# A change to a kernel

A Trainium2 kernel in raw Bass. Each change is traced through the code before it is run; then its result is given, and at the end why.

## The inputs

The reference program's inputs, by name, type and shape:

~~~text
L0_attn_X: float32 [1, 4096, 256]
L0_attn_Wq: float32 [256, 256]
L0_attn_bq: float32 [256]
L0_attn_Wk: float32 [256, 256]
L0_attn_bk: float32 [256]
L0_attn_Wv: float32 [256, 256]
L0_attn_bv: float32 [256]
L0_ffn_wqkv: float32 [2, 256, 1536]
L0_ffn_q_scale: float32 [2, 64]
L0_ffn_k_scale: float32 [2, 64]
L0_ffn_wo: float32 [2, 512, 256]
L0_ffn_ln_g: float32 [2, 256]
L0_ffn_ln_b: float32 [2, 256]
L0_ffn_w1: float32 [2, 256, 1364]
L0_ffn_b1: float32 [2, 1364]
L0_ffn_w2: float32 [2, 682, 256]
L0_ffn_b2: float32 [2, 256]
L0_c: float32 [1, 256]
L0_wmod: float32 [256, 1536]
L1_attn_W_Q: float32 [256, 256]
L1_attn_W_K: float32 [256, 256]
L1_attn_W_V: float32 [256, 256]
L1_attn_W_O: float32 [256, 256]
L1_ffn_gate_w: float32 [256, 8]
L1_ffn_w1: float32 [8, 256, 1024]
L1_ffn_w2: float32 [8, 1024, 256]
L1_c: float32 [1, 256]
L1_wmod: float32 [256, 1536]
~~~

## The kernel

This version passes the check below. Parts that the changes do not touch are left out, as marked.

~~~python
import math
from contextlib import ExitStack, contextmanager
import numpy as np
import concourse.bass as bass
from concourse import mybir
F32 = mybir.dt.float32
F16 = mybir.dt.float16
BF16 = mybir.dt.bfloat16
I32 = mybir.dt.int32
U32 = mybir.dt.uint32
ACT = mybir.ActivationFunctionType
ALU = mybir.AluOpType
AX = mybir.AxisListType
P = 128
N = 4096
# ... lines 16 to 18 left out
CHUNK = 512
# ... lines 20 to 23 left out
DEPTH, HEADS, DH, WINDOW = 2, 8, 64, 128
INNER = HEADS * DH
# ... lines 26 to 78 left out
def statistics_on_vector(dve, m, b, s):
    even, odd, sq_even, sq_odd = m.six[:, :, 1], m.six[:, :, 4], m.six[:, :, 2], m.six[:, :, 5]
    dve.tensor_tensor(b.half_gap[:, :], even, odd, ALU.subtract).then_inc(s["moments"], 1)
# ... lines 82 to 154 left out
def statistics_of_part(dve, m, b, s, n):
# ... lines 156 to 158 left out
    dve.tensor_tensor(b.half_gap[:, part], even, odd, ALU.subtract).then_inc(s["moments"], 1)
# ... lines 160 to 215 left out
def attention0_projections(nc, m, a):
    with ExitStack() as ctx:
# ... lines 218 to 221 left out
        bcol = {n: sb(f"b{n}", [P, KD]) for n in "qk"}
# ... lines 223 to 226 left out
        with stage(nc, "a0", "w_in", "normed", "turned", "ht", "mm", "high", "ev", "v", "v_high", "v_low") as (block, s):
            @block.sync
            def _(sp):
                for n in "qkv":
                    sp.dma_start(w[n][:, :, :], a[f"W{n}"].rearrange("(k p) e -> p k e", p=P)).then_inc(s["w_in"], 16)
                for n in "qk":
# ... lines 233 to 236 left out
            def _(dve):
                credit(dve, s["normed"], s["ev"], s["v"])
                def norm(c, u):
                    need(dve, s["turned"], KD * (c - 1))
                    for j in range(TPC):
                        t = c * TPC + j
                        n = dve.tensor_scalar(normed[:, u, j:j + 1, :], m.x[:, bass.ts(t, 1), :], m.mean[:, bass.ts(t, 1)],
                                              m.rstd[:, bass.ts(t, 1)], ALU.subtract, ALU.mult)
                    n.then_inc(s["normed"], 1)
                def outputs(c, u):
                    dve.wait_ge(s["w_in"], 16 * LOADS)
                    for n in range(2 * KD):
                        need(dve, s["high"], 2 * KD * c + n + 1)
                        to, b = (m.qt, bcol["q"]) if n < KD else (m.kt, bcol["k"])
                        dve.scalar_tensor_tensor(to[:, n % KD, 1, bass.ts(c, CHUNK)], m.ps[:, 2 + n, :], b[:, n % KD:n % KD + 1],
                                                 to[:, n % KD, 0, bass.ts(c, CHUNK)], ALU.add, ALU.subtract).then_inc(s["ev"], 1)
# ... lines 253 to 261 left out
                def high(c, u):
                    act.wait_ge(s["w_in"], 16 * LOADS)
                    for n in range(2 * KD):
                        need(act, s["mm"], 6 * c + n + 1)
                        to, b = (m.qt, bcol["q"]) if n < KD else (m.kt, bcol["k"])
                        act.activation(to[:, n % KD, 0, bass.ts(c, CHUNK)], m.ps[:, 2 + n, :], ACT.Identity,
                                       bias=b[:, n % KD:n % KD + 1]).then_inc(s["high"], 1)
                    for b in range(2):
                        need(act, s["v"], 2 * c + b + 1)
                        act.copy(m.v[:, bass.ts(c * 2 + b, 2), 0:D], v[:, b, :, :]).then_inc(s["v_high"], 1)
# ... lines 272 to 279 left out
            def _(pool):
                credit(pool, s["v_low"])
                pool.memset(m.v[:, :, D:D + V_ONES], 1.0)
                def low(c, u):
                    for b in range(2):
                        need(pool, s["v_high"], 2 * c + b + 1)
                        pool.tensor_tensor(m.v[:, bass.ts(c * 2 + b, 2), D + V_ONES:], v[:, b, :, :], m.v[:, bass.ts(c * 2 + b, 2), 0:D],
                                           ALU.subtract).then_inc(s["v_low"], 1)
                in_pairs(pool, CHUNKS, low)
            @block.tensor
            def _(pe):
# ... lines 291 to 298 left out
                def products(c, u):
                    pe.wait_ge(s["w_in"], 16 * LOADS)
                    need(pe, s["ht"], KD * (c + 1))
                    for n in range(2 * KD):
                        need(pe, s["ev"], 2 * KD * (c - 1) + n + 1)
                        o = n % KD
                        for k in range(KD):
                            mm = pe.matmul(m.ps[:, 2 + n, :], w["qk"[n // KD]][:, k, o * P:(o + 1) * P], ht[:, u, k, :],
# ... lines 307 to 323 left out
        self.layer, self.to, self.at, self.width, self.loads = layer, to, at, width, loads
# ... lines 325 to 343 left out
        to = whole[:, 0:2 * D].rearrange("p (k e) -> p k e", k=2)
# ... lines 345 to 356 left out
        to = whole[:, 0:PIECE].rearrange("p (k e) -> p k e", k=tiles)
# ... lines 358 to 360 left out
def attention0(nc, m, f):
    Q = 2 * P
# ... lines 363 to 365 left out
    RING, PARTS, SCORE_BANKS = 24, 4, 3
    OUT, TOP = 3, 7
    WIDE = D + V_ONES
    def after(eng, sem, n):
        if n > 0:
            eng.wait_ge(sem, n)
    with ExitStack() as ctx:
# ... lines 373 to 375 left out
        parts = sb("parts", [P, PARTS, 2, 2, Q], F16)
# ... lines 377 to 387 left out
        with stage(nc, "s0", "w_whole", "w_scaled", "w_high", "w_low", "w_free", "w_out", "ones", "scored", "copied", "max", "merged", "turned", "top", "lowered", "diagonal", "spread", "shift", "less", "exp", "high", "low", "pv",
                   "recip", "gated", "x") as (block, s):
            @block.gpsimd
            def _(pool):
                pool.memset(ones[:, :], 1.0).then_inc(s["ones"], 1)
                def split_piece(n):
# ... lines 394 to 400 left out
                    pool.tensor_tensor(split[:, 1, 0:width], whole[:, 0:width], split[:, 0, 0:width], ALU.subtract).then_inc(s["w_low"], 1)
# ... lines 402 to 423 left out
            def _(pe):
# ... lines 425 to 445 left out
                def weigh(n):
# ... lines 447 to 450 left out
                    for u in range(2):
                        out = m.ps[:, OUT + 2 * (b % 2) + u, :]
                        for t in range(2):
                            high, low = (parts[:, n % PARTS, part, t, u * P:(u + 1) * P] for part in range(2))
# ... lines 455 to 470 left out
            def _(act):
# ... lines 472 to 475 left out
                def take_shift(b):
                    act.wait_ge(s["spread"], b + 1)
                    after(act, s["less"], KEY_PAIRS * (b - 1))
                    act.copy(shift[:, b % 2, :], m.ps[:, TOP, Q:2 * Q]).then_inc(s["shift"], 1)
                def soften(n):
# ... lines 481 to 485 left out
                    act.copy(parts[:, n % PARTS, 0, :, :], now).then_inc(s["high"], 1)
                for n in range(STEPS + SOFT):
                    if n < STEPS:
                        copy(n)
                    if n % KEY_PAIRS == 2 and KEY_PAIRS < n <= STEPS + 2:
                        take_shift(n // KEY_PAIRS - 1)
# ... lines 492 to 494 left out
            def _(dve):
                def less(n):
# ... lines 497 to 499 left out
                    dve.tensor_tensor(now, now, shift[:, b % 2, :].unsqueeze(1).broadcast_to([P, 2, Q]), ALU.subtract).then_inc(s["less"], 1)
                def low(n):
                    dve.wait_ge(s["high"], n + 1)
                    dve.tensor_tensor(parts[:, n % PARTS, 1, :, :], ring[:, n % RING, :, :], parts[:, n % PARTS, 0, :, :],
                                      ALU.subtract).then_inc(s["low"], 1)
# ... lines 505 to 567 left out
def transformer_input(nc, m, f, next_c, next_wmod):
    NEG = -1e30
    FIRST, SLOTS = TPC, 3
    GATES_AFTER = 6
    with ExitStack() as ctx:
# ... lines 573 to 578 left out
        with stage(nc, "y0", "table_in", "attention_in", "zeroed", "selected", "spread", "minus", "normed", "scaled", "y", "rows_out", *MODULATION, *STATISTICS) as (block, s):
            parts = slice(0, FIRST), slice(FIRST, TILES)
# ... lines 581 to 608 left out
            def _(dve):
                statistics_on_vector(dve, m, b, s)
                replicate_on_vector(dve, b, s)
                for n, part in enumerate(parts):
# ... lines 613 to 623 left out
            def _(pool):
# ... lines 625 to 629 left out
                for part in parts:
# ... lines 631 to 647 left out
ROW_STATISTICS = "moments", "half", "shifted", "sums", "var", "rstd", "back"
EARLY_TILES = 24
ROW_PARTS = (0, EARLY_TILES), (EARLY_TILES, TILES)
def half_rows_on_vector(dve, m, s, n):
# ... lines 652 to 654 left out
    dve.tensor_tensor(gap, even, odd, ALU.subtract).then_inc(s["moments"], 1)
# ... lines 656 to 669 left out
def rows_on_vector(dve, m, s, n):
# ... lines 671 to 675 left out
    dve.tensor_tensor(mean, first, second, ALU.add).then_inc(s["sums"], 1)
    dve.tensor_tensor(gap, first, second, ALU.subtract).then_inc(s["sums"], 1)
    dve.tensor_tensor(rstd, m.sq[:, 0, part], m.moved[:, 1, part], ALU.add).then_inc(s["sums"], 1)
    dve.wait_ge(s["sums"], 3)
    dve.tensor_scalar(mean, mean, 0.5, None, ALU.mult).then_inc(s["sums"], 1)
    dve.tensor_scalar(rstd, rstd, 1.0 / D, LN_EPS, ALU.mult, ALU.add).then_inc(s["sums"], 1)
    dve.scalar_tensor_tensor(gap, gap, 0.25, gap, ALU.mult, ALU.mult).then_inc(s["sums"], 1)
    dve.wait_ge(s["sums"], 6)
# ... lines 684 to 701 left out
    for to, name in ((b.lng, "ln_g"), (b.lnb, "ln_b")):
# ... lines 703 to 708 left out
def local_attention(nc, m, b, f, layer):
    SCALE = 64.0
    TERMS = (0, 0), (0, 1), (1, 0)
    QK = 2 * INNER
    PAIRS = HEADS // 2
    ROUNDS = 2
    RING, SLOTS, EDGE = 6, 3, 16
    Q_BANK, K_BANK, V_BANK, FOUND, SCORE, OUT = 0, 1, 2, 3, 5, 7
# ... lines 717 to 722 left out
    with ExitStack() as ctx:
# ... lines 724 to 731 left out
        squares = sb("squares", [P, QK])
        straight = sb("straight", [P, 2, QK])
# ... lines 734 to 736 left out
        parts = sb("parts", [P, 2, 2, 2, INNER], F16)
# ... lines 738 to 748 left out
        def exists(w):
            return 0 <= w < TILES
# ... lines 751 to 753 left out
        def after(eng, sem, n):
            if n > 0:
                eng.wait_ge(sem, n)
# ... lines 757 to 760 left out
        with stage(nc, f"la{layer}", "mlp_in", "six", *ROW_STATISTICS, "consts", "y_high", "y_low", "y_even", "y_odd", "edge", "qk_mm", "v_mm", "table_even", "table_odd", "cs", "squares", "summed", "ss", "rnorm",
                   "rot", "added", "qk", "high", "low", "q_even", "q_odd", "k_even", "k_odd", "q_next", "k_before", "found", "top", "shift", "shift_t", "rows_even", "rows_odd",
# ... lines 763 to 765 left out
                if w >= 0:
                    eng.wait_ge(sems[w % 2], 16 * (w // 2 + 1))
            def rows_landed(eng, w):
                eng.wait_ge(rows_in[w % 2], 16 * (2 * (w // 2 + 1) - (w % 2 == 0)))
            @block.sync
            def _(sp):
                sp.wait_ge(s["consts"], 1)
                def turn_shift(w):
                    sp.wait_ge(s["shift"], w + 1)
                    sp.dma_start_transpose(shift_t[:, w % 2, :], shift[:, w % 2, :]).then_inc(s["shift_t"], 16)
                def turn_k(w):
                    sp.wait_ge(s["low"], w + 1)
                    after(sp, s["score"], ROUNDS * (w - SLOTS + 1))
                    after(sp, s["k_before"], w - SLOTS + 1)
                    sp.dma_start_transpose(kt[:, w % SLOTS, :, :, 1, :].rearrange("p a g t -> p (a g) t"),
                                           parts[:, w % 2, 1, :, :].rearrange("p a e -> p (a e)")).then_inc(k_in[w % 2], 16)
                def turn_q(w):
                    sp.dma_start_transpose(qt[:, w % SLOTS, :, :, 0, :].rearrange("p a g t -> p (a g) t"),
                                           parts[:, w % 2, 0, :, :].rearrange("p a e -> p (a e)")).then_inc(q_in[w % 2], 16)
                def place_shift(w):
                    sp.wait_ge(s["shift_t"], 16 * (w + 1))
                    after(sp, s["score"], ROUNDS * (w - 1))
                    for b in range(2):
                        if exists(w - b):
                            sp.dma_start(m.band[0:1, (w - b) % 2, :, b, :], shift_t[0:HEADS, w % 2, :]).then_inc(rows_in[w % 2], 16)
                def turn_y(w):
                    sp.wait_ge(s["y_low"], w + 1)
                    after(sp, s["v_mm"], w - RING + 2)
                    if w % RING == RING - 1:
                        after(sp, s["edge"], w // RING)
                    at = EDGE + w % RING * P
                    sp.dma_start_transpose(yt[:, :, :, at:at + P].rearrange("p a k t -> p (a k) t"),
                                           y_parts[:, w % 2, :, :].rearrange("p a d -> p (a d)")).then_inc(y_in[w % 2], 16)
                def load_table(w):
# ... lines 800 to 807 stand in the diff
                        turn_k(i + 2)
                        turn_q(i + 2)
                    if exists(i + 1):
                        place_shift(i + 1)
                    if exists(i + 6):
                        turn_y(i + 6)
                    if i == LOAD:
                        load_mlp(sp, m, b, f, layer, s["mlp_in"])
                    if i == DOWN:
                        move_down(sp, m, s, 0)
                    if i == UP:
                        move_up(sp, m, s, 0)
                run(step)
                sp.wait_ge(s["mlp_in"], 16 * MLP_LOADS)
                sp.wait_ge(s["back"], 32)
            @block.gpsimd
            def _(pool):
                pool.memset(yt[:, :, 1, EDGE - 1:EDGE], 0.0)
                pool.memset(shift[:, :, :], 0.0)
                pool.memset(ones[:, :], 1.0)
                pool.memset(m.moved[:, :, :], 0.0)
                pool.memset(m.next[:, :, :], 0.0)
                pool.memset(b.b1[:, :, MLP_TILES - 1:MLP_TILES], 0.0)
                pool.tensor_scalar(gain_rot[:, :, 0, :], gain[:, :, 1, :], -1.0, None, ALU.mult)
                pool.tensor_copy(gain_rot[:, :, 1, :], gain[:, :, 0, :]).then_inc(s["consts"], 1)
                pool.wait_ge(s["consts"], 1)
                def normalise(w):
                    pool.wait_ge(s["rnorm"], w + 1)
                    pool.wait_ge(s["added"], w + 1)
                    whole = straight[:, w % 2, :].rearrange("p (h d) -> p h d", d=DH)
                    pool.tensor_tensor(whole, whole, rnorm[:, :].unsqueeze(2).broadcast_to([P, 2 * HEADS, DH]), ALU.mult).then_inc(s["qk"], 1)
                def low_o(w):
                    pool.wait_ge(s["ot_high"], w + 1)
                    pool.tensor_tensor(ot[:, 1, :, :].rearrange("p g t -> p (g t)"), o[:, :, :].rearrange("p r t -> p (r t)"),
                                       ot[:, 0, :, :].rearrange("p g t -> p (g t)"), ALU.subtract).then_inc(s["ot_low"], 1)
                def tables(w):
                    landed(pool, table_in, w)
                    after(pool, s["rot"], w - 1)
                    for n, g in ((0, gain), (1, gain_rot)):
                        t = pool.tensor_tensor(cs[:, w % 2, n, :].rearrange("p (q h d) -> p q h d", q=2, h=2),
                                               table[:, w % 2, 2 * n:2 * n + 2, :]
                                               .unsqueeze(2).broadcast_to([P, 2, 2, HALF]), g[:, :, :, :], ALU.mult)
                    t.then_inc(s["cs"], 1)
                def edge(w):
                    landed(pool, y_in, w - 1)
                    pool.wait_ge(s["v_mm"], w - RING + 1)
                    last = EDGE + RING * P - 1
                    pool.tensor_copy(yt[:, :, 1, EDGE - 1:EDGE], yt[:, :, 1, last:last + 1]).then_inc(s["edge"], 1)
                def low_y(w):
                    pool.wait_ge(s["y_high"], w + 1)
                    pool.tensor_tensor(y_parts[:, w % 2, 1, :], m.y[:, w, :], y_parts[:, w % 2, 0, :], ALU.subtract).then_inc(s["y_low"], 1)
                def add(w):
                    pool.wait_ge(s["rot"], w + 1)
                    pool.tensor_tensor(straight[:, w % 2, :], straight[:, w % 2, :], crossed[:, :], ALU.add).then_inc(s["added"], 1)
                def norms(w):
# ... lines 863 to 880 stand in the diff
            @block.tensor
            def _(pe):
                pe.wait_ge(s["consts"], 1)
                def find(w, r):
                    if r == 0:
                        landed(pe, q_in, w)
                        landed(pe, k_in, w)
                        after(pe, s["k_before"], w)
                    after(pe, s["top"], ROUNDS * w + r)
                    first = 0 if w else 1
                    for g in range(2):
                        for h in range(2):
                            mm = pe.matmul(m.ps[:, FOUND + h, g * 2 * P + first * P:(g + 1) * 2 * P],
                                           qt[rows(h), w % SLOTS, 0, 2 * r + g, 0, :],
                                           kt[rows(h), w % SLOTS, 0, 2 * r + g, first:2, :].rearrange("p b k -> p (b k)"),
                                           start=True, stop=True, skip_group_check=True)
                    mm.then_inc(s["found"], 1)
                def score(w, r):
                    rows_landed(pe, w)
                    blocks = 1
                    if exists(w + 1):
                        blocks = 2
                        rows_landed(pe, w + 1)
                        pe.wait_ge(s["q_next"], w + 1)
                    after(pe, s["exp"], ROUNDS * w + r)
                    for b in range(blocks):
                        for h in range(2):
                            out = m.ps[:, SCORE + h, :].rearrange("p (g b q) -> p g b q", g=2, b=2)[:, :, b, :]
                            first = head(r, h, 0)
                            pe.matmul(out, m.spread[:, b, :], m.band[:, w % 2, first:first + 2, b, :], start=(b == 0), stop=False, skip_group_check=True)
                    for g in range(2):
                        for i, (own, key) in enumerate(TERMS):
                            for h in range(2):
                                mm = pe.matmul(m.ps[:, SCORE + h, g * 2 * P:(g * 2 + blocks) * P], kt[rows(h), w % SLOTS, key, 2 * r + g, 1, :],
# ... lines 915 to 980 left out
            def _(act):
# ... lines 982 to 989 left out
                        act.activation(weights[:, w % 2, r, :, :, 0, :],
                                       m.ps[:, SCORE:SCORE + 2, :].rearrange("p h (g b q) -> p h g b q", g=2, b=2)[:, :, :, 0, :],
                                       ACT.Exp, scale=SOFTEN).then_inc(s["exp"], 1)
                def queries_for_before(w):
                    landed(act, q_in, w)
                    after(act, s["score"], ROUNDS * (w - SLOTS))
                    act.activation(qt[:, (w - 1) % SLOTS, :, :, 1, :], qt[:, w % SLOTS, :, :, 0, :], ACT.Copy, scale=m.rebase[:, w:w + 1]).then_inc(s["q_next"], 1)
                def keys_before(w):
                    landed(act, k_in, w - 1)
                    after(act, s["found"], ROUNDS * (w - SLOTS + 1))
                    act.activation(kt[:, w % SLOTS, :, :, 0, :], kt[:, (w - 1) % SLOTS, :, :, 1, :], ACT.Copy, scale=m.rebase[:, w:w + 1]).then_inc(s["k_before"], 1)
                def high_o(w):
                    act.wait_ge(s["o"], ROUNDS * (w + 1))
                    after(act, s["proj"], w)
                    act.copy(ot[:, 0, :, :].rearrange("p g t -> p (g t)"), o[:, :, :].rearrange("p r t -> p (r t)")).then_inc(s["ot_high"], 1)
                def high(w):
                    act.wait_ge(s["qk"], w + 1)
                    landed(act, q_in, w - 2)
                    landed(act, k_in, w - 2)
                    act.copy(parts[:, w % 2, :, 0, :], straight[:, w % 2, :].rearrange("p (n e) -> p n e", n=2)).then_inc(s["high"], 1)
                def square(w):
                    act.wait_ge(s["qk_mm"], 2 * w + 2)
                    after(act, s["summed"], w)
                    act.activation(squares[:, :], m.ps[:, Q_BANK:K_BANK + 1, :].rearrange("p b e -> p (b e)"), ACT.Square).then_inc(s["squares"], 1)
                def take_v(w):
                    act.wait_ge(s["v_mm"], w + 1)
                    after(act, s["pv"], ROUNDS * (w - SLOTS + 2))
                    act.activation(v[:, w % SLOTS, :], m.ps[:, V_BANK, :], ACT.Copy, scale=1 / SCALE).then_inc(s["v"], 1)
                def take_shift(w):
                    act.wait_ge(s["top"], ROUNDS * (w + 1))
                    after(act, s["shift_t"], 16 * (w - 1))
                    act.activation(shift[:, w % 2, 0:HEADS], top[:, w % 2, :], ACT.Copy, scale=-1.0).then_inc(s["shift"], 1)
                def high_y(w):
# ... lines 1023 to 1048 stand in the diff
                dve.wait_ge(s["consts"], 1)
                def find(w, r):
                    dve.wait_ge(s["found"], ROUNDS * w + r + 1)
                    after(dve, s["top"], ROUNDS * w + r)
                    after(dve, s["shift"], w - 1)
                    first = 0 if w else P
                    for g in range(2):
                        for h in range(2):
                            n = head(r, h, g)
                            t = dve.tensor_tensor_reduce(masked[:, h, g, first:2 * P], m.ps[:, FOUND + h, g * 2 * P + first:(g + 1) * 2 * P], near[:, first:2 * P],
                                                         1.0, -3e38, ALU.add, ALU.max, top[:, w % 2, n:n + 1])
# ... lines 1060 to 1067 stand in the diff
                    after(dve, s["added"], w)
                    after(dve, s["low"], w - 1)
                    qk = m.ps[:, Q_BANK:K_BANK + 1, :].rearrange("p b (h d) -> p b h d", d=DH)
                    to = straight[:, w % 2, :].rearrange("p (b h d) -> p b h d", b=2, d=DH)
                    to_crossed = crossed[:, :].rearrange("p (b h d) -> p b h d", b=2, d=DH)
                    cos, sin = (cs[:, w % 2, n, :].rearrange("p (b d) -> p b d", b=2).unsqueeze(2) for n in range(2))
                    dve.tensor_tensor(to, qk, cos.broadcast_to([P, 2, HEADS, DH]), ALU.mult)
                    for half in range(2):
                        here, there = slice(half * HALF, (half + 1) * HALF), slice((1 - half) * HALF, (2 - half) * HALF)
                        t = dve.tensor_tensor(to_crossed[:, :, :, here], qk[:, :, :, there],
                                              sin[:, :, :, here].broadcast_to([P, 2, HEADS, HALF]), ALU.mult)
                    t.then_inc(s["rot"], 1)
                def sums(w):
                    after(dve, s["rnorm"], w)
                    dve.tensor_reduce(ss[:, :], squares[:, :].rearrange("p (h d) -> p h d", d=DH), AX.X, ALU.add).then_inc(s["summed"], 1)
                    dve.wait_ge(s["summed"], w + 1)
                    dve.tensor_scalar(ss[:, :], ss[:, :], 1e-24 * SCALE ** 2, None, ALU.max).then_inc(s["ss"], 1)
                def divide(w, r):
                    dve.wait_ge(s["pv"], ROUNDS * w + r + 1)
                    after(dve, s["ot_low"], w)
                    dve.reciprocal(rtotal[:, :], m.ps[:, OUT, 2 * P:3 * P]).then_inc(s["recip"], 1)
                    dve.wait_ge(s["recip"], ROUNDS * w + r + 1)
                    dve.tensor_tensor(o[:, r, :].rearrange("p (d q) -> p d q", d=2), m.ps[:, OUT, 0:2 * P].rearrange("p (d q) -> p d q", d=2),
                                      rtotal[:, :].unsqueeze(1).broadcast_to([P, 2, P]), ALU.mult).then_inc(s["o"], 1)
                def residual(w):
                    dve.wait_ge(s["proj"], w + 1)
                    y = m.y[:, w, :]
                    dve.scalar_tensor_tensor(y, m.ps[:, V_BANK, 0:D], 1 / SCALE, y, ALU.mult, ALU.add).then_inc(s["y"], 1)
                def halves(w):
                    dve.wait_ge(s["y"], w + 1)
                    for h in range(2):
                        n = dve.bn_stats(m.y_six[:, h, w, :], m.y[:, w, h * P:(h + 1) * P])
                    n.then_inc(s["six"], 1)
                def step(i):
                    if exists(i + 2):
# ... lines 1103 to 1112 stand in the diff
                        divide(i - 1, 1)
                    if exists(i + 2):
                        find(i + 2, 0)
                    if exists(i + 4):
                        rotate(i + 4)
                    if exists(i + 2):
                        find(i + 2, 1)
                    if i == HALF_ROWS:
                        dve.wait_ge(s["six"], EARLY_TILES)
                        half_rows_on_vector(dve, m, s, 0)
                    if i == ROWS:
                        rows_on_vector(dve, m, s, 0)
                run(step)
                dve.wait_ge(s["mlp_in"], 16 * MLP_LOADS)
                dve.tensor_scalar(b.b1_scaled[:, :], b.b1[:, 0, :], WEIGHT_SCALE, None, ALU.mult)
def gated_mlp(nc, m, b, a, layer, masks):
    SCALE = MLP_SCALE
    TERMS = (0, 0), (0, 1), (1, 0)
    ET = MLP_TILES
    TURN_AT = ET - 4
    NORMED_BY = {1: 0, 2: 1, 4: 2, 5: 3}
    REST = HID - (ET - 1) * P
    W2_LOADS = 4
    sizes = [min(P, HID - e * P) for e in range(ET)]
    low_rest = slice(REST_AT, REST_AT + REST)
    def gate_rows(e):
        return low_rest if e == ET - 1 else slice(0, P)
    last = layer == DEPTH - 1
    with ExitStack() as ctx:
        def sb(name, shape, dt=F32):
            return ctx.enter_context(nc.sbuf_tensor(f"gm{layer}_{name}", shape, dt))
        normed = sb("normed", [P, 2, TPC, D])
        ht_whole = sb("ht_whole", [P, 2, KD, CHUNK + 4])
        ht = sb("ht", [P, 2, 2, KD, CHUNK], F16)
# ... lines 1147 to 1152 left out
        after = statistics_buffers(nc, ctx, "gm") if last else None
        with stage(nc, f"gm{layer}", "weighted", "x", "consts", *(f"x_{n}" for n in STATISTICS), "next_in", "w2_in", "minus", "first", *ROW_STATISTICS, "zeroed", "before", "normed", "turned", "ht_whole", "ht_high", "ht", "a_mm", "g_mm", "gelu",
# ... lines 1155 to 1161 left out
            def exists(c):
                return not isinstance(c, int) or c < CHUNKS
# ... lines 1164 to 1193 left out
            def _(dve):
                credit(dve, s["normed"], s["ht"], s["hid_whole"], s["hid"], s["y"])
                def norm(c, u, rows=range(TPC)):
                    need(dve, s["turned"], KD * (c - 1))
                    for j in rows:
                        t = bass.ts(c * TPC + j, 1)
                        for h, (mean, rstd) in enumerate(((m.own[:, 0, :], m.own[:, 1, :]), (m.next[:, 0, :], m.next[:, 1, :]))):
                            n = dve.tensor_scalar(normed[:, u, j:j + 1, h * P:(h + 1) * P], m.y[:, t, h * P:(h + 1) * P],
                                                  mean[:, t], rstd[:, t], ALU.subtract, ALU.mult)
                    if TPC - 1 in rows:
                        n.then_inc(s["normed"], 1)
                def ht_low(c, u):
                    need(dve, s["a_mm"], ET * (c - 1))
                    for k in range(KD):
                        need(dve, s["ht_high"], KD * c + k + 1)
                        dve.tensor_tensor(ht[:, u, 1, k, :], ht_whole[:, u, k, 0:CHUNK], ht[:, u, 0, k, :], ALU.subtract).then_inc(s["ht"], 1)
                def gate(c, u, between=None):
                    if exists(c + 2):
                        dve.wait_ge(s["back"], 32)
                    def low(e):
# ... lines 1214 to 1216 left out
                        dve.scalar_tensor_tensor(to, hid_whole[rows, e % 2, :], 1 / SCALE, hid[rows, u, 0, e, :],
                                                 ALU.mult, ALU.subtract).then_inc(s["hid"], 1)
# ... lines 1219 to 1322 left out
                    def high(e):
                        need(act, s["hid_whole"], ET * c + e + 1)
                        rows = slice(0, sizes[e])
                        act.activation(hid[rows, u, 0, e, :], hid_whole[rows, e % 2, :], ACT.Copy, scale=1 / SCALE).then_inc(s["hid_high"], 1)
# ... lines 1327 to 1408 left out
def load_keys(sp, m, c, loaded):
    for half in range(2):
        for part in range(KEY_PARTS):
            row = half * ROWS + part * L1_DH
            sp.dma_start(m.keys[row:row + L1_DH, :, c * CHUNK:(c + 1) * CHUNK],
                         m.qk[1, part % 2, :, c * CHUNK:(c + 1) * CHUNK]
                         .rearrange("(d pair two) t -> two d pair t", d=L1_DH, two=2)[half]).then_inc(loaded, 16)
def load_queries(sp, m, b, place, loaded):
    j = CHUNK_ORDER[place]
    for half in range(2):
        for n, part in enumerate((0, 0, 1)):
            row = half * ROWS + n * L1_DH
            sp.dma_start(b.q[row:row + L1_DH, place % 2, :, :],
                         m.qk[0, part, :, j * CHUNK:(j + 1) * CHUNK]
                         .rearrange("(d pair two) t -> two d pair t", d=L1_DH, two=2)[half]).then_inc(loaded, 16)
def attention1_projections(nc, m, a, b):
    OUTS = 2 * KD
    HP = P // 2
    STORES = 2
    with ExitStack() as ctx:
# ... lines 1429 to 1434 left out
        straight = sb("straight", [P, OUTS, CHUNK])
        crossed = sb("crossed", [P, 2, CHUNK])
        parts = sb("parts", [P, OUTS, 2, CHUNK], F16)
        minus = sb("minus", [P, TILES])
        ones16 = b.q[0:SHIFT_ROWS, 0, 0, :]
        with stage(nc, "a1", "w_in", "modb_in", "table_even", "table_odd", "ones", "ones16", "q_in", "minus", "normed", "turned", "ht", "mm", "v_mm", "rot", "sum", "high", "low", "v", "out_0", "out_1", "out_2", "out_3", "ones_in", "keys_in") as (block, s):
            table_in, parts_out = (s["table_even"], s["table_odd"]), [s[f"out_{n}"] for n in range(OUTS)]
            @block.sync
            def _(sp):
# ... lines 1444 to 1451 left out
                def store(c, u):
                    for n in range(OUTS):
                        for part, made in enumerate((s["high"], s["low"])):
                            need(sp, made, OUTS * c + n + 1)
                            rows = m.qk[n // KD, part, :, :].rearrange("(d i h) t -> i d h t", d=L1_DH, i=KD)[n % KD]
                            sp.dma_start(rows[:, :, bass.ts(c, CHUNK)], parts[:, n, part, :]).then_inc(parts_out[n], 16)
# ... lines 1458 to 1474 left out
            def _(pool):
# ... lines 1476 to 1482 left out
                def add(c, u):
                    for n in range(OUTS):
                        need(pool, s["rot"], OUTS * c + n + 1)
                        pool.tensor_tensor(straight[:, n, :], straight[:, n, :], crossed[:, n % 2, :], ALU.add).then_inc(s["sum"], 1)
                ahead_in_pairs(pool, CHUNKS, load, add)
            @block.vector
            def _(dve):
                credit(dve, s["rot"], s["low"])
                dve.scalar_tensor_tensor(minus[:, :], m.mean[:, :], -1.0, m.rstd[:, :], ALU.mult, ALU.mult).then_inc(s["minus"], 1)
                def rotate(c, u):
                    dve.wait_ge(table_in[u], (c - u) * 8 + 16)
                    def low(n):
                        need(dve, s["high"], OUTS * c + n + 1)
                        dve.tensor_tensor(parts[:, n, 1, :], straight[:, n, :], parts[:, n, 0, :], ALU.subtract).then_inc(s["low"], 1)
                    for n in range(OUTS):
# ... lines 1498 to 1500 left out
                        dve.scalar_tensor_tensor(straight[:, n, :], m.ps[:, 2 + n, :], scale, table[:, u, 0, :], ALU.mult, ALU.mult)
# ... lines 1502 to 1512 left out
            def _(act):
# ... lines 1514 to 1528 left out
                def high(c, u, norm_ahead=None):
                    for n in range(OUTS):
                        if norm_ahead and n == KD:
                            norm_ahead()
                        need(act, s["sum"], OUTS * c + n + 1)
                        need(act, parts_out[n], 16 * STORES * c)
                        act.copy(parts[:, n, 0, :], straight[:, n, :]).then_inc(s["high"], 1)
                    for b in range(2):
                        need(act, s["v_mm"], 2 * c + b + 1)
                        act.copy(m.v17[:, bass.ts(c * 2 + b, 2), :, 0:L1_DH],
                                 m.ps[:, 6 + b, :].rearrange("p (j h d) -> p j h d", j=2, d=L1_DH)).then_inc(s["v"], 1)
# ... lines 1540 to 1591 left out
    low, high = slice(0, ROWS), slice(ROWS, P)
# ... lines 1593 to 1654 left out
def attention1(nc, m, b):
    OUT, TURN = 6, 7
    SLOTS = 3
# ... lines 1658 to 1668 left out
    with ExitStack() as ctx:
# ... lines 1670 to 1679 left out
        with stage(nc, "at", *(f"keys_{c}" for c in late), "q_even", "q_odd", "found", "max", "top", "shift_high", "shift", "top_t", "shift_t", "rows_in", "score", "exp", "pv", "o_t", "o_turned",
# ... lines 1681 to 1866 left out
            def _(pool):
                for u in range(len(UNITS)):
# ... lines 1869 to 1874 left out
                    pool.tensor_tensor(low, minus_top[:, u % 2, :], high, ALU.subtract).then_inc(s["shift"], 1)
TE = TILES * EXPERTS
SLOT_TILES = TOPK // P
def output_and_scores(nc, m, a):
    SLOTS = 3
    EARLY = 6
    O_BANK, OUT_BANK, H_BANK, SCORES_BANK, PROBS_BANK = 0, 2, 4, 6, 7
    PARTS = range(0, EARLY), range(EARLY, CHUNKS)
# ... lines 1883 to 1890 left out
    with ExitStack() as ctx:
# ... lines 1892 to 1904 left out
        parts = sb("parts", [P, SLOTS, TPC, 2, D], F16)
        scores = room(2, CHUNK)
        with stage(nc, "os", "wo_in", "gate_in", "o_turned", "ot", "out", "gated", "x", "six", "moments", "var", "rstd", "minus", "normed", "scaled", "h",
# ... lines 1908 to 1911 left out
            def exists(c):
                return 0 <= c < CHUNKS
            @block.sync
            def _(sp):
                sp.dma_start(wo[:, :, :], a["WO"].rearrange("(k p) e -> p k e", p=P)).then_inc(s["wo_in"], 16)
                sp.dma_start(gate_w[:, :, :], a["L1_ffn_gate_w"].rearrange("(k p) e -> p k e", p=P)).then_inc(s["gate_in"], 16)
                for c in range(CHUNKS):
                    sp.wait_ge(s["h_low"], c + 1)
                    sp.dma_start(m.h[c * CHUNK:(c + 1) * CHUNK, 0:D].rearrange("(t p) d -> p t d", p=P),
                                 parts[:, c % SLOTS, :, :, :].rearrange("p t a d -> p t (a d)").bitcast(F32)).then_inc(h_out[c % SLOTS], 16)
# ... lines 1922 to 1979 left out
            def _(act):
# ... lines 1981 to 1985 left out
                        act.copy(ot[:, c % 2, k, :], m.ps[:, O_BANK + k, :]).then_inc(s["ot"], 1)
                def normalise(c):
                    act.wait_ge(s["minus"], c + 1)
                    if c >= SLOTS:
                        act.wait_ge(s["h_turned"], KD * (c - SLOTS + 1))
                        act.wait_ge(s["h_low"], c - SLOTS + 1)
                    for j in range(TPC):
                        t = c * TPC + j
                        n = act.activation(h[:, c % SLOTS, j, :], m.x[:, t, :], ACT.Identity, bias=minus[:, t:t + 1], scale=m.rstd[:, t:t + 1])
                    n.then_inc(s["normed"], 1)
                def take_h(c):
                    if c >= 2:
                        act.wait_ge(s["scores_t"], c - 1)
                    for k in range(KD):
                        act.wait_ge(s["h_turned"], KD * c + k + 1)
                        act.copy(ht[:, c % 2, k, :], m.ps[:, H_BANK + k, :]).then_inc(s["ht"], 1)
                def high(c):
                    act.wait_ge(s["h"], c + 1)
                    if c >= SLOTS:
                        act.wait_ge(h_out[c % SLOTS], 16 * (c // SLOTS))
                    act.copy(parts[:, c % SLOTS, :, 0, :], h[:, c % SLOTS, :, :]).then_inc(s["h_high"], 1)
                def take_scores(c):
                    act.wait_ge(s["scores_t"], c + 1)
                    if c >= 2:
                        act.wait_ge(s["turned"], c - 1)
                    act.copy(scores[0:EXPERTS, c % 2, :], m.ps[0:EXPERTS, SCORES_BANK, :]).then_inc(s["scores"], 1)
                take_o(0)
                take_o(1)
                for i in range(CHUNKS + 3):
                    if exists(i - 1):
                        normalise(i - 1)
                    if exists(i - 3):
                        take_scores(i - 3)
# ... lines 2019 to 2026 stand in the diff
                    act.activation(probs, probs, ACT.Exp).then_inc(s["exp"], 1)
            @block.vector
            def _(dve):
                def gate(c):
                    if c >= 2:
                        dve.wait_ge(s["x"], c - 1)
                    for half in range(2):
                        dve.wait_ge(s["out"], 2 * c + half + 1)
                        dve.tensor_tensor(gated[:, c % 2, 2 * half:2 * half + 2, :], m.ps[:, OUT_BANK + half, :].rearrange("p (t d) -> p t d", d=D),
                                          m.modb[:, 2:3, :].broadcast_to([P, 2, D]), ALU.mult).then_inc(s["gated"], 1)
                def residual(c):
                    dve.wait_ge(s["gated"], 2 * c + 2)
                    dve.tensor_tensor(m.x[:, tiles[c], :], m.x[:, tiles[c], :], gated[:, c % 2, :, :], ALU.add).then_inc(s["x"], 1)
                def statistics(c):
                    part = tiles[c]
                    dve.wait_ge(s["x"], c + 1)
                    for j in range(TPC):
                        n = dve.bn_stats(m.six[:, c * TPC + j, :], m.x[:, c * TPC + j, :])
                    n.then_inc(s["six"], 1)
                    dve.wait_ge(s["six"], c + 1)
                    even, odd, sq_even, sq_odd = (m.six[:, part, i] for i in (1, 4, 2, 5))
                    dve.tensor_tensor(half_gap[:, part], even, odd, ALU.subtract)
                    dve.tensor_tensor(var[:, part], sq_even, sq_odd, ALU.add)
                    dve.tensor_tensor(m.mean[:, part], even, odd, ALU.add).then_inc(s["moments"], 1)
                    dve.wait_ge(s["moments"], 3 * c + 1)
                    dve.tensor_scalar(var[:, part], var[:, part], 1.0 / D, LN_EPS, ALU.mult, ALU.add)
                    dve.scalar_tensor_tensor(half_gap[:, part], half_gap[:, part], 0.25, half_gap[:, part], ALU.mult, ALU.mult).then_inc(s["moments"], 1)
                    dve.tensor_scalar(m.mean[:, part], m.mean[:, part], -0.5, None, ALU.mult).then_inc(s["moments"], 1)
                    dve.wait_ge(s["moments"], 3 * c + 2)
                    dve.tensor_tensor(m.rstd[:, part], var[:, part], half_gap[:, part], ALU.add).then_inc(s["var"], 1)
                def modulate(c):
                    now = h[:, c % SLOTS, :, :]
                    dve.wait_ge(s["normed"], c + 1)
# ... lines 2060 to 2062 left out
                def softmax(n):
# ... lines 2064 to 2070 left out
                    dve.tensor_tensor(probs, in_bank[n][:, now, :], top[:, now].unsqueeze(2).broadcast_to(shape), ALU.subtract).then_inc(s["less"], 1)
# ... lines 2072 to 2087 left out
            def _(pool):
                def low(c):
                    pool.wait_ge(s["h_high"], c + 1)
                    pool.tensor_tensor(parts[:, c % SLOTS, :, 1, :], h[:, c % SLOTS, :, :], parts[:, c % SLOTS, :, 0, :], ALU.subtract).then_inc(s["h_low"], 1)
# ... lines 2092 to 2104 left out
def expert_buffers(nc, ctx):
# ... lines 2106 to 2112 left out
    b.parts = [lambda u, i: b.w1[:, u, i, :, :].rearrange("p k f -> p (k f)"), lambda u, i: b.w2[:, u, i, :, :].rearrange("p f d -> p (f d)")]
# ... lines 2114 to 2117 left out
def choose_tokens(nc, m, b, a):
# ... lines 2119 to 2128 left out
    with ExitStack() as ctx:
# ... lines 2130 to 2161 left out
        with stage(nc, "ct", "w_in", "w_high", "w_low", "zero", "cleared", "zeroed", "ones", "lanes", "masks", "probs_out", "split", "digit", "trial", "hits", "sum", "count", "kept", "bound",
# ... lines 2163 to 2197 left out
            def _(act):
                act.wait_ge(s["w_in"], 32)
                for w in range(2):
                    act.activation(b.parts[w](0, 0), b.whole[:, w, :], ACT.Copy, scale=EXPERT_SCALE).then_inc(s["w_high"], 1)
# ... lines 2202 to 2236 left out
            def _(dve):
# ... lines 2238 to 2246 left out
                def low_weights(w, columns):
                    dve.wait_ge(s["w_high"], w + 1)
                    dve.scalar_tensor_tensor(b.parts[w](0, 1)[:, columns], b.whole[:, w, columns], EXPERT_SCALE, b.parts[w](0, 0)[:, columns],
                                             ALU.mult, ALU.subtract).then_inc(s["w_low"], 1)
# ... lines 2251 to 2310 left out
def experts(nc, m, b, a):
# ... lines 2312 to 2315 left out
    with ExitStack() as ctx:
# ... lines 2317 to 2326 left out
        with stage(nc, "ex", "w_in", "w_high", "w_low", "which", "h_even_0", "h_even_1", "h_odd_0", "h_odd_1", "ht", "up", "gelu",
                   "hid_high", "hid", "gate", "down", "y", "added", "summed", "issue") as (block, s):
            h_in = (s["h_even_0"], s["h_even_1"]), (s["h_odd_0"], s["h_odd_1"])
            def exists(e):
                return not isinstance(e, int) or e < EXPERTS
# ... lines 2332 to 2354 left out
            def _(act):
# ... lines 2356 to 2359 left out
                def split(e, u):
# ... lines 2361 to 2363 left out
                    for w in range(2):
                        act.activation(b.parts[w](u, 0), b.whole[:, w, :], ACT.Copy, scale=SCALE).then_inc(s["w_high"], 1)
# ... lines 2366 to 2442 left out
            def _(dve):
                credit(dve, s["w_low"], s["hid"], s["gate"], s["y"])
                def split(e, u):
                    for w in range(2):
                        need(dve, s["w_high"], 2 * (e - 1) + w + 1)
                        dve.scalar_tensor_tensor(b.parts[w](u, 1), b.whole[:, w, :], SCALE, b.parts[w](u, 0), ALU.mult, ALU.subtract).then_inc(s["w_low"], 1)
                def low(e, x, between=None):
                    n = e * HALVES + x
                    for f in range(FT):
                        need(dve, s["hid_high"], FT * n + f + 1)
                        dve.tensor_tensor(hid[:, x, 1, f, :], hid_whole[:, f % 2, :], hid[:, x, 0, f, :], ALU.subtract).then_inc(s["hid"], 1)
# ... lines 2454 to 2550 left out
def program(nc, a, out):
    m = Memory()
    with ExitStack() as ctx:
# ... lines 2554 to 2602 left out
        m.qk = nc.dram_tensor("qk_parts", [2, 2, D, N], F16).ap()
# ... lines 2604 to 2632 left out
~~~

## The check

Each version is built for the chip and then run in the instruction-level simulator with its race detector on. The run must end, and the outputs must be finite and agree with the reference within bounds. A version can fail by a data race, a semaphore race, a deadlock, NaN or inf, wrong values, a read of memory that it has not written, or a refusal by the build. The simulator fills memory that was never written with NaN and refuses most reads of bytes that still belong to an earlier tile. The race detector takes semaphore waits and drains, with what follows from them, as order. Queue order serves between TensorE's matmuls and transposes, except in the row-tile case below; on another engine it does not order a compute instruction's write after an earlier compute instruction's read, whatever the distance. It also counts as data races, when nothing orders them, two engines on one PSUM bank and 32-partition quadrant, reads included; two matmuls from different row tiles of one tiling mode into one bank and quadrant; and two Pool instructions in which different Q7 cores both read or both write the same 16 partitions, the cores being counted from each operand's start partition. A wait on an engine's compute instruction covers its earlier compute instructions. Most reads of SBUF or PSUM bytes last written under another tensor's name are refused, padding included.

## Change 1, to the kernel above

~~~diff
--- before.py
+++ after.py
@@ -800,8 +800,8 @@
                     after(sp, s["cs"], w - 1)
                     sp.dma_start(table[:, w % 2, :, :], f["rotary"][w * P:(w + 1) * P, :, :]).then_inc(table_in[w % 2], 16)
                 def step(i):
-                    if exists(i + 5):
-                        load_table(i + 5)
+                    if exists(i + 6):
+                        load_table(i + 6)
                     if exists(i + 1):
                         turn_shift(i + 1)
                     if exists(i + 2):
@@ -863,18 +863,20 @@
                     pool.wait_ge(s["ss"], w + 1)
                     pool.tensor_tensor(rnorm[:, :], ss[:, :], m.minus_half[:, 0:2 * HEADS], ALU.pow).then_inc(s["rnorm"], 1)
                 def step(i):
-                    if exists(i + 4):
-                        tables(i + 4)
+                    if exists(i + 7):
+                        low_y(i + 7)
                     if exists(i + 5) and i + 5 and (i + 5) % RING == 0:
                         edge(i + 5)
                     if exists(i + 3):
                         add(i + 3)
-                        norms(i + 3)
+                    if exists(i + 5):
+                        tables(i + 5)
+                    if exists(i + 3):
                         normalise(i + 3)
                     if exists(i - 1):
                         low_o(i - 1)
-                    if exists(i + 6):
-                        low_y(i + 6)
+                    if exists(i + 4):
+                        norms(i + 4)
                     if i == POWER:
                         rows_on_gpsimd(pool, m, s, 0)
                 run(step)
@@ -1023,26 +1025,26 @@
                     landed(act, y_in, w - 2)
                     act.copy(y_parts[:, w % 2, 0, :], m.y[:, w, :]).then_inc(s["y_high"], 1)
                 def step(i):
+                    if exists(i + 1):
+                        take_shift(i + 1)
                     if exists(i - 1):
                         soften(i - 1, 1)
+                    if exists(i + 7):
+                        high_y(i + 7)
                     if exists(i + 4):
                         square(i + 4)
-                    if exists(i + 7):
-                        high_y(i + 7)
-                    if exists(i + 3) and i + 3:
-                        keys_before(i + 3)
+                    if exists(i + 2) and i + 2:
+                        queries_for_before(i + 2)
                     if exists(i):
                         soften(i, 0)
                     if exists(i - 1):
                         high_o(i - 1)
+                    if exists(i + 3):
+                        high(i + 3)
                     if exists(i + 1):
                         take_v(i + 1)
-                    if exists(i + 3):
-                        high(i + 3)
-                    if exists(i + 2):
-                        take_shift(i + 2)
-                    if exists(i + 2) and i + 2:
-                        queries_for_before(i + 2)
+                    if exists(i + 3) and i + 3:
+                        keys_before(i + 3)
                 run(step)
             @block.vector
             def _(dve):
@@ -1060,8 +1062,8 @@
                     t.then_inc(s["top"], 1)
                 def low(w):
                     dve.wait_ge(s["high"], w + 1)
-                    dve.scalar_tensor_tensor(parts[:, w % 2, :, 1, :], straight[:, w % 2, :].rearrange("p (n e) -> p n e", n=2), 1.0, parts[:, w % 2, :, 0, :],
-                                             ALU.mult, ALU.subtract).then_inc(s["low"], 1)
+                    dve.tensor_tensor(parts[:, w % 2, :, 1, :], straight[:, w % 2, :].rearrange("p (n e) -> p n e", n=2), parts[:, w % 2, :, 0, :],
+                                      ALU.subtract).then_inc(s["low"], 1)
                 def rotate(w):
                     dve.wait_ge(s["squares"], w + 1)
                     dve.wait_ge(s["cs"], w + 1)
@@ -1103,10 +1105,10 @@
                         low(i + 2)
                     if exists(i - 1):
                         divide(i - 1, 0)
-                    if exists(i + 3):
-                        sums(i + 3)
                     if exists(i - 3):
                         halves(i - 3)
+                    if exists(i + 4):
+                        sums(i + 4)
                     if exists(i - 2):
                         residual(i - 2)
                     if exists(i - 1):
@@ -2019,8 +2021,8 @@
                     if exists(i + 2):
                         take_o(i + 2)
                     if exists(i - 2):
+                        take_h(i - 2)
                         high(i - 2)
-                        take_h(i - 2)
                 for n, part in enumerate(PARTS):
                     probs = m.probs[:, part.start * TPC:part.stop * TPC, :]
                     act.wait_ge(s["less"], n + 1)
~~~

### Trace

1. The diff, in order.
 - SP `step`: `load_table(i + 5)` becomes `load_table(i + 6)` (`table`, `table_in`, wait on `cs`).
 - Pool `step`: `low_y` moves to i+7 at the head, `tables` moves from i+4 to i+5, and `norms` moves from i+3 to i+4, now after `normalise(i + 3)` and `low_o` (`rnorm`, `ss`, `cs`, `y_parts`, `straight`).
 - ACT `step`: `take_shift(i + 1)` goes to the head (it was i+2, late), `high_y` goes ahead of `square`, and `queries_for_before`, `high`, `take_v`, `keys_before` are reordered.
 - DVE `low`: `scalar_tensor_tensor` with 1.0 becomes `tensor_tensor` subtract.
 - DVE `step`: `sums(i + 3)` becomes `sums(i + 4)`, and `halves` goes ahead of it (`squares`, `ss`).
 - `output_and_scores`, ACT: `take_h(i - 2)` goes before `high(i - 2)`.

2. Table load. `load_table(w)` has `after(sp, s["cs"], w - 1)`. For w = i+6 this needs `cs` at i+5, which `tables(i + 4)` gives. Pool now issues that call in step i-1. At i = 0, SP loads table 6 once `tables(4)` is counted. Slot 6 % 2 = 0 was last read by `tables(4)`. Slot and wait agree, and no wait points to a later step.

3. `tables(i + 5)` writes `cs[:, w % 2]` after `after(pool, s["rot"], w - 1)`. For w = 5 it needs `rot` 4, given by `rotate(3)`, the last reader of slot 1. DVE does `rotate(i + 4)` in step i, so `rotate(3)` is in step -1. `landed(pool, table_in, w)` covers the load, which SP issues one step earlier. Closed.

4. `take_shift(i + 1)` waits `top` at 2(i+2). DVE issues `find(i + 1, 0)` and `find(i + 1, 1)` in its step i-1. SP `turn_shift(i + 1)` in step i waits for this shift, which ACT now issues at the head of its step i. DVE `find(i + 2)` needs `after(dve, s["shift"], w - 1)`, a count of i+1, given by `take_shift(i)` in ACT step i-1. For i = 5: `top` 14 comes from DVE step 4, and `find(7)` needs `shift` 6, from ACT step 4. There is no cycle in these links.

5. `low_y(i + 7)` on Pool waits `y_high` i+8, given by ACT `high_y(i + 7)` in step i, ahead of `square`. Before it in ACT step i stand `take_shift(i + 1)` and `soften(i - 1, 1)`, which depend on finds and scores of earlier tiles. SP `turn_y(i + 6)` needs `y_low` i+7, given one Pool step earlier. The PE step is left out, so its place in the chain cannot be read. No printed wait closes a loop.

6. DVE `low`: output fp16 `parts`, inputs fp32 `straight` and fp16 `parts`, all in SBUF. Subtraction without the factor 1.0 gives the same number. `low` still waits `high` w+1. The operands are legal for VectorE and nothing else reads differently.

7. `sums`. Printed body: `after(dve, s["rnorm"], w)`, then `dve.tensor_reduce(ss[:, :], squares[:, :]...)` incrementing `summed`, then a wait on `summed` itself. Question: what orders the read of `squares` after ACT's `square(w)`, which increments `squares`? The only printed DVE wait on that semaphore is in `rotate`: `dve.wait_ge(s["squares"], w + 1)`. Before the change, `rotate(i + 4)` in step i preceded `sums(i + 3)` for the same tile by a step: tile 3 was rotated in step -1 and summed in step 0. After it, `sums(i + 4)` and `rotate(i + 4)` share step i, and `sums` comes first. The wait has therefore moved behind the read.

8. First trip. The first DVE step with any work is i = -4: `low(-2)`, `divide(-5, 0)` and `halves(-7)` are skipped by `exists`, and `sums(0)` runs. `after(..., 0)` emits nothing. The only wait DVE has passed is `dve.wait_ge(s["consts"], 1)`. ACT's `square(0)` needs `qk_mm` 2, hence matmuls after PE's own `consts` wait and operands from `turn_y(0)`, which waits `y_low`. Pool issues `low_y(0)` only after `pool.wait_ge(s["consts"], 1)`. So `square(0)` lies a transpose DMA and several matmuls after `consts`, while `sums(0)` starts at `consts`. `squares` is allocated by this stage with `sb("squares", [P, QK])`, and its one printed writer is `square`. The first reduce therefore meets bytes that nothing has written under the name `squares`: either NaN fill or the bytes of an earlier tensor. This is certain on any schedule.

9. Middle trip, i = 5: `sums(9)` waits `rnorm` 9, from `norms(8)`, which says only that `ss` of tile 8 was made. `square(9)` is in ACT step 5. `low(7)` waits `high` 8, ACT step 4, before it. At best `squares` still holds tile 8, and `square(9)` waits `summed` 9 only. Read and write of tile 9 have no printed order, so an unordered pair stands here too. Last trip, `sums(31)` at i = 27, has the same shape.

10. `norms(i + 4)` rewrites the single `rnorm` buffer after `normalise(i + 3)` reads it, both on Pool. Its wait is `ss` w+1. Formerly `sums(w)` followed `low(w - 1)` in one DVE step, hence `high` and `qk` of tile w-1, so `ss` proved `normalise(w - 1)` finished. Now `sums(w)` follows `low(w - 2)` only: for w = 1, in step -3, `low(-1)` does not exist. The write of `rnorm` after `normalise(0)`'s read has only the queue for order, which does not count. This is a second unordered pair, met later than step 8. The Trainium skill's GPSIMD page warns likewise that consecutive Pool instructions are no barrier between cores.

11. ACT `high(i + 3)` waits `qk` i+4, from Pool `normalise(i + 3)` in step i, whose `rnorm` now comes a step earlier. `keys_before(i + 3)` waits for `turn_k(i + 2)`, SP step i. Both producers depend on earlier ACT work, so the order closes.

12. `take_h` before `high` in `output_and_scores`: `take_h` waits `scores_t` c-1 and `h_turned`; `high` waits `h` and its store. Each keeps its own waits and destination (`ht`, `parts`). `h_turned` comes from TensorE's turn of `h`. No printed line makes it wait for `high`; the PE lines are left out.

13. Weighing. The certain fault is step 8: in the first working DVE step `squares` is reduced before any write, so a refused read should come ahead of the races. The same missing wait also leaves the data race of step 9, and step 10 adds another on `rnorm`. Those would be reported when the later access arrives. The forecast is a read of memory not written under its name, with a race report as the nearest alternative.

Verdict before the run: it reads memory that it has not written, or goes out of bounds (chance of passing: 3 in 100).

### Result

The version read memory that it had not written, or went out of bounds.

~~~text
RuntimeError: Attempt to read data for sbuf tensor la0_squares (id: 87) accessed memory that's potentially conflicting with
  - y0_sign (line 106, 
~~~

## Trying a fix

Step 8 found it: `la0_squares` (id 87) is read before `square(0)` writes it. `y0_sign` (line 106) names the conflicting earlier tensor; the message is cut there. `sums` must follow `rotate`'s wait, which delays no `find`. Step 10's `rnorm` pair needs a `qk` wait.

~~~diff
--- before.py
+++ after.py
@@ -862,4 +862,5 @@
                 def norms(w):
                     pool.wait_ge(s["ss"], w + 1)
+                    after(pool, s["qk"], w)
                     pool.tensor_tensor(rnorm[:, :], ss[:, :], m.minus_half[:, 0:2 * HEADS], ALU.pow).then_inc(s["rnorm"], 1)
                 def step(i):
@@ -1108,6 +1109,4 @@
                     if exists(i - 3):
                         halves(i - 3)
-                    if exists(i + 4):
-                        sums(i + 4)
                     if exists(i - 2):
                         residual(i - 2)
@@ -1118,4 +1117,5 @@
                     if exists(i + 4):
                         rotate(i + 4)
+                        sums(i + 4)
                     if exists(i + 2):
                         find(i + 2, 1)
~~~

`rotate(w)` waits `squares` w+1, so the reduce after it reads tile w, and `square(w + 1)` still waits `summed`. `sums(i + 4)` needs `norms(i + 3)` from Pool step i-1; the new `qk` wait counts `normalise(w - 1)`, already issued. No semaphore count changes. The remaining risk is an order in the left-out PE step, or a hazard of the other moves that the refused read hid. Chance of passing: 80 in 100.

The patched version passed the check.

The run confirms that the patch cures the refused read; it was not run on a chip. `sums` keeps tile i+4 but gives up its place ahead of `residual` and `find(i + 2, 0)`. `find(i + 2, 1)` stands behind the reduce and its `rnorm` and `summed` waits, as it did in change 1. "must follow `rotate`'s wait" says too much: a wait in `sums` would also order it. No run tested the `qk` wait alone. It serves the check: on a chip each Q7 core finishes its share of `normalise(w - 1)` before it starts on `norms(w)`, and both take the same partitions of `rnorm` on the same core.

## Why change 1 failed

The deciding rule is in the check's text and was borne out by the refusal: most reads of bytes last written under another tensor's name are refused. Before the change, `rotate(i + 4)` stood one DVE step ahead of the `sums` of the same tile, so its wait on `squares` covered the reduce as well.

A chip could be harmed too, not run: the Trainium skill's architecture page says engines synchronize only through semaphores, so the reduce could sum stale bytes.

The trace in hindsight. Steps 7 and 8 decided it. The result settles step 8's alternative: bytes of an earlier tensor.

Step 9 is false in "At best `squares` still holds tile 8": `square(9)` waits `summed` 9, given by `sums(8)`, so it may finish before `sums(9)`, and tile 9 is then there. Its "`square(9)` waits `summed` 9 only" also omits the wait on `qk_mm` 20. The missing order is real.

Step 10 is false in "warns likewise": the page speaks of partitions a different core wrote, while `rnorm` and `straight` are taken over whole partitions from 0. Its race under the check follows from the rule on queue order, but no run reported it; the patched version closes it with `after(pool, s["qk"], w)` in `norms`.

Steps 5, 8 and 12 rest partly on left-out PE lines, so step 8's "certain on any schedule" claims more than the printed code shows.

To carry over. When a software-pipelined step reorders or advances a consumer, list the waits it inherited from calls earlier on the same engine, and run the first trip to see whether a wait, on its input's semaphore or on one that implies it, still stands before the read.
